# A change to a kernel

A Trainium2 kernel in raw Bass. Each change is traced through the code before it is run; then its result is given, and at the end why.

## The inputs

From the reference program:

~~~python
kernel_name = 'mk_adaln_d1_jaxref_r8_c0910b'
_drawn_inputs = setup_inputs
def setup_inputs(seed: int=0):
    np.random.seed(seed)
    _w = jnp.asarray
    def _L0_attn_setup():
        import jax, jax.numpy as jnp
        import numpy as np
        NUM_HEADS = 16
        BASE = 10000.0
        def _rope(t, cos_t, sin_t):
            k_max = t.shape[-1] // 2
            tr = t.reshape(*t.shape[:-1], k_max, 2)
            x0, x1 = (tr[..., 0], tr[..., 1])
            out = jnp.stack([cos_t * x0 - sin_t * x1, sin_t * x0 + cos_t * x1], axis=-1)
            return out.reshape(t.shape)
        key = jax.random.key(seed)
        ks = jax.random.split(key, 5)
        b, n, c = (4, 512, 128)
        return {'x': jax.random.normal(ks[0], (b, n, c), jnp.float32), 'W_qk': jax.random.normal(ks[1], (2 * c, c), jnp.float32) * 0.02, 'b_qk': jax.random.normal(ks[2], (2 * c,), jnp.float32) * 0.02, 'lepe_w': jax.random.normal(ks[3], (c, 1, 3), jnp.float32) * 0.1, 'lepe_b': jax.random.normal(ks[4], (c,), jnp.float32) * 0.02}
    _L0_attn_in = _L0_attn_setup()
    def _L0_ffn_setup():
        import jax, jax.numpy as jnp
        import numpy as np
        B, N, DIM = (2, 256, 128)
        HEADS, DIM_HEAD, EXPERTS = (8, 64, 8)
        SCALE = DIM_HEAD ** (-0.5)
        key = jax.random.key(seed)
        ks = jax.random.split(key, 6)
        dim_inner = HEADS * DIM_HEAD
        return {'x': jax.random.normal(ks[0], (B, N, DIM), jnp.float32), 'w_q': jax.random.normal(ks[1], (DIM, dim_inner), jnp.float32) * 0.02, 'w_k': jax.random.normal(ks[2], (DIM, dim_inner), jnp.float32) * 0.02, 'w_gate': jax.random.normal(ks[3], (DIM, HEADS * EXPERTS), jnp.float32) * 0.02, 'value_experts': jax.random.normal(ks[4], (EXPERTS, HEADS, DIM, DIM_HEAD), jnp.float32) * 0.02, 'output_experts': jax.random.normal(ks[5], (EXPERTS, HEADS, DIM_HEAD, DIM), jnp.float32) * 0.02}
    _L0_ffn_in = _L0_ffn_setup()
    _L0_c = _w((lambda *s: np.random.randn(*s).astype(np.float32) * 0.05)(4, 128))
    _L0_wmod = _w((lambda *s: np.random.randn(*s).astype(np.float32) * 0.05)(128, 6 * 128) * 128 ** (-0.5))
    _d = {'L0_attn_x': _L0_attn_in['x'], 'L0_attn_W_qk': _L0_attn_in['W_qk'], 'L0_attn_b_qk': _L0_attn_in['b_qk'], 'L0_attn_lepe_w': _L0_attn_in['lepe_w'], 'L0_attn_lepe_b': _L0_attn_in['lepe_b'], 'L0_ffn_w_q': _L0_ffn_in['w_q'], 'L0_ffn_w_k': _L0_ffn_in['w_k'], 'L0_ffn_w_gate': _L0_ffn_in['w_gate'], 'L0_ffn_value_experts': _L0_ffn_in['value_experts'], 'L0_ffn_output_experts': _L0_ffn_in['output_experts'], 'L0_c': _L0_c, 'L0_wmod': _L0_wmod}
    _x0 = _d['L0_attn_x']
    _d['L0_attn_x'] = jax.random.normal(jax.random.fold_in(jax.random.key(seed), 1), (4, 1024, 128), dtype=_x0.dtype)
    del _x0
    return _d
def setup_inputs(seed=0):
    import zlib
    import numpy as np
    out = dict(_drawn_inputs(seed))
    spreads = {}
    factors = {'L0_attn_W_qk': 8.0,
     'L0_attn_b_qk': 24.395,
     'L0_attn_lepe_b': 8.0,
     'L0_ffn_w_q': 8.0,
     'L0_ffn_w_k': 8.0,
     'L0_ffn_w_gate': 8.0,
     'L0_ffn_value_experts': 8.0,
     'L0_ffn_output_experts': 8.0}
    for name, (base, spread) in spreads.items():
        noise = np.random.default_rng([zlib.crc32(name.encode()), seed]).standard_normal(out[name].shape)
        drawn = base * np.exp(spread * noise) if base else spread * noise
        out[name] = jnp.asarray(drawn.astype(out[name].dtype))
    for name, factor in factors.items():
        out[name] = (out[name] * factor).astype(out[name].dtype)
    return out
~~~

## The kernel

This version passes the check below. Parts that the changes do not touch are left out, as marked.

~~~python
from contextlib import ExitStack
import numpy as np
import concourse.bass as bass
from concourse import mybir
B, N, C = 4, 1024, 128
T = N // 128
LH = 16
LD = C // LH
H, K, E = 8, 64, 8
HP = H // 2
EC = E * K // 128
SCALE = float(K) ** -0.5
EPS = 1e-5
MASKED = -1e30
SATURATED = 17.0
MOD_SA, MOD_CA, MOD_GA, MOD_SB, MOD_CB, MOD_GB = range(6)
CONSTS = {"ident": C, "rot": C, "rot_t": C, "same_head": C, "head_of": LH, "rank": E, "expert_of": EC,
          "causal": 128, "causal_t": 128, "row_of": H * 128}
KEPT = 7
CONST_AT = {n: sum(list(CONSTS.values())[:i]) for i, n in enumerate(CONSTS)}
MAX_ORDER = [4, 0, 5, 1, 6, 2, 7, 3]
KEY_ORDER = [0, 4, 1, 5, 2, 6, 3, 7]
HEAD_ORDER = [(what, n) for what, ns in (
# ... lines 24 to 28 left out
PROJECTED = [2, 3, 5, 7, 8, 8, 8, 8, 8]
VALUES_MAX = {(t, e): (h, n) for h, at in enumerate(
    (((4, 0), (4, 2), (4, 4), (4, 6), (5, 0), (5, 2), (5, 4), (5, 6)),
     ((6, 1), (6, 3), (6, 5), (6, 7), (7, 1), (7, 2), (7, 4), (7, 5)))) for n, (t, e) in enumerate(at)}
VALUES_ROW = {(6, 0): 0, (7, 7): 1}
P_AT = [128 * (T * j - j * (j - 1) // 2) for j in range(T + 1)]
SMALL_LOADS = 10
DVE_STEPS = 48
def adaln_block(nc, x, w_qk_t, b_q, b_k, lepe_w, lepe_b, w_q, w_k, w_gate, v_exp, o_exp, c_t, w_mod, consts, out):
    f32, bf16, u32, f32r = mybir.dt.float32, mybir.dt.bfloat16, mybir.dt.uint32, mybir.dt.float32r
    ALU, ACT, AX = mybir.AluOpType, mybir.ActivationFunctionType, mybir.AxisListType
    ctx = ExitStack()
    with ctx:
        def sb(name, shape, dt=f32):
            return ctx.enter_context(nc.sbuf_tensor(name, shape, dt))
        per_batch = {}
        def sem(name, per=0):
            made = ctx.enter_context(nc.semaphore(name))
            per_batch[id(made)] = per
            return made
        def own(h):
            return slice(K * (h % 2), K * (h % 2) + K)
        def other(h):
            return own(h + 1)
        def tiles(ap, w=C):
            return ap.rearrange("p (t c) -> p t c", c=w)
        small_loaded = sem("small_loaded")
        proj_loaded = sem("proj_loaded")
        silu_exp_ready = sem("silu_exp_ready")
        silu_ready = sem("silu_ready")
        mod_ps_ready = sem("mod_ps_ready")
        setup_ready = sem("setup_ready")
        wait_carried = sem("wait_carried")
        x_loaded = sem("x_loaded", 16)
        mod_picked = sem("mod_picked", 1)
        var_ready = sem("var_ready", 2)
        rstd_ready = sem("rstd_ready", 2)
        xn_ready = sem("xn_ready", 2 * T)
        xnT_ps = sem("xnT_ps", 2)
        hT_ready = sem("hT_ready", 1)
        h2T_ready = sem("h2T_ready", 1)
        hn_ps = sem("hn_ps", 1)
        hn_ready = sem("hn_ready", 1)
        q_ps = sem("q_ps", 1)
        k_ps = sem("k_ps", 1)
        qneg_ready = sem("qneg_ready", 1)
        kneg_ready = sem("kneg_ready", 1)
        qexp_ready = sem("qexp_ready", 1)
        kexp_ready = sem("kexp_ready", 1)
        qT_ready = sem("qT_ready", 1)
        k_ready = sem("k_ready", 1)
# ... lines 80 to 88 left out
        att_ps = sem("att_ps", 1)
# ... lines 90 to 95 left out
        logit_ps = sem("logit_ps", 1)
# ... lines 97 to 102 left out
        val_ps = sem("val_ps", T * E)
# ... lines 104 to 133 left out
        dve_step = sem("dve_step", DVE_STEPS)
# ... lines 135 to 137 left out
        def const(name, rows=128):
            at, tensor = CONST_AT[name], cst
            if at >= kept:
                at, tensor = at - kept, cst_once
            return tensor[0:rows, at:at + CONSTS[name]]
        ident = const("ident")
        wqk_sb = sb("wqk_sb", [C, 2 * C])
        bq_sb, bk_sb = sb("bq_sb", [C, 1]), sb("bk_sb", [1, C])
        bq1_sb, bqm_sb = sb("bq1_sb", [C, 1]), sb("bqm_sb", [C, 1])
        lw_sb, lb_sb = sb("lw_sb", [C, 3]), sb("lb_sb", [C, 1])
        wq_sb, wk_sb = sb("wq_sb", [C, H * K]), sb("wk_sb", [C, H * K])
        wg_sb = sb("wg_sb", [C, H * E])
        v_w = sb("v_w", [C, E, H * K])
        o_w = sb("o_w", [128, H * EC, C])
        cT_sb, sig_sb, silu_sb = sb("cT_sb", [C, B]), sb("sig_sb", [C, B]), sb("silu_sb", [C, B])
        mod_sb = sb("mod_sb", [C, 6, B])
        ga_row = sb("ga_row", [128, B, C])
        ident_b = sb("ident_b", [128, 128], bf16)
        causal_b, causal_tb = sb("causal_b", [128, 128], bf16), sb("causal_tb", [128, 128], bf16)
        row_of_b = sb("row_of_b", [H, H * 128], bf16)
        ones_sb = sb("ones_sb", [1, 128])
        half_sb = sb("half_sb", [128, T])
        x_sb, x1_sb = sb("x_sb", [128, T, C]), sb("x1_sb", [128, T, C])
        modb, gb_sb = sb("modb", [C, 6]), sb("gb_sb", [C, 1])
        stats, mv, ve = sb("stats", [128, T, 6]), sb("mv", [128, T, 2]), sb("ve", [128, T])
        rstd = sb("rstd", [128, T])
        p_sb = sb("p_sb", [128, 2, P_AT[T]])
        spare = p_sb[:, :, :].rearrange("p a n -> p (a n)")
        xn, att, x1_next = (tiles(spare[:, i * N:(i + 1) * N]) for i in range(3))
        conv, ke, qe, qT, kn = (spare[:, i * N:(i + 1) * N] for i in range(3, 8))
        lg, eq, mask = (spare[:, 4 * N + i * N // 2:4 * N + (i + 1) * N // 2].rearrange("p (t e) -> p t e", e=E)
                        for i in range(3))
        hT = sb("hT", [C, N + 2])
        h2T = sb("h2T", [C, N])
        selT = h2T[0:H, 0:N // 2].bitcast(bf16)
        v_sb = sb("v_sb", [128, T, H, K + 1])
        v_flat = v_sb[:, :, :, :].rearrange("p t h k -> p (t h k)")
        hn = v_flat[:, 0:T * (C + 1)].rearrange("p (t c) -> p t c", c=C + 1)
        yT, out_sb = v_flat[:, 2 * N:3 * N], tiles(v_flat[:, 3 * N:4 * N])
        o_sb = sb("o_sb", [128, T, H, K])
        qk = sb("qk", [128, 2, HP, N])
        q_hl, k_hh = sb("q_hl", [128, 3, N], f32r), sb("k_hh", [128, 3, N], f32r)
        q_hm, k_l1 = sb("q_hm", [128, 2, N], f32r), sb("k_l1", [128, 2, N], f32r)
        spread_all = qk[:, :, :, :].rearrange("p a h n -> p (a h) n")
        z, oT = spread_all[:, 0:4], spread_all[:, 4:8]
        wmod_sb, sign_sb = spread_all[:, 7, 0:6 * C], spread_all[:, 6, 0:B * C]
        cst_once = spread_all[:, 0:2, :].rearrange("p h n -> p (h n)")[:, 0:sum(CONSTS.values()) - kept]
        def wmod_view(m):
            return wmod_sb[:, m * C:(m + 1) * C]
        kv_sb, rkv_sb = sb("kv_sb", [C, C]), sb("rkv_sb", [C, C])
        kvz = sb("kvz", [C, C + LH])
        ksum = sb("ksum", [C, 1])
        den = sb("den", [128, T * LH])
        top, best, sel = sb("top", [128, T * H]), sb("best", [128, T * H]), sb("sel", [128, T * H])
        gate = sb("gate", [128, T * H])
        m8, mrow = sb("m8", [128, 2, T]), sb("mrow", [T, 2, 128], f32r)
        rden = sb("rden", [128, 2, 4])
        PS = ctx.enter_context(nc.psum_tensor("PS", [128, 8 * 512], f32))
        def bank(i, n=1):
            return PS[:, i * 512:(i + n) * 512]
        def max_slot(h, t):
            return bank(4 if h < 2 else 1, 2) if t >= 4 else bank(6 if h < 2 else 0)
        block = ctx.enter_context(nc.Block())
        class Counts:
            def __init__(self, eng, first=0):
                self.eng, self.held, self.start = eng, None, {}
                self.ahead = 0
                self.target = eng.alloc_register(f"{eng.engine.name}_target")
                for per in sorted({p for p in per_batch.values() if p}):
                    self.start[per] = eng.alloc_register(f"{eng.engine.name}_start_{per}")
                    eng.reg_mov(self.start[per], first * per)
            def __call__(self, sem, count):
                per = per_batch[id(sem)]
                count += any(sem is s for s in one_ahead.values()) + self.ahead * per
                assert count > 0
                if self.held != (per, count):
                    self.eng.reg_add(self.target, self.start[per], count)
                    self.held = (per, count)
                return self.target
            def next_batch(self):
                self.held = None
                for per, register in self.start.items():
                    self.eng.reg_add(register, register, per)
        @block.sync
        def _(sp):
            x_v = x.rearrange("b (t p) c -> b p t c", p=128)
            out_v = out.rearrange("b (t p) c -> b p t c", p=128)
            sp.dma_start(x_sb[:], x_v[0, :, :, :]).then_inc(x_loaded, 16)
            small = ((cT_sb[:], c_t), (wmod_sb, w_mod), (cst[:], consts[:, 0:kept]), (cst_once, consts[:, kept:]),
                     (wqk_sb[:], w_qk_t), (bq_sb[:], b_q), (bk_sb[:], b_k), (lw_sb[:], lepe_w), (lb_sb[:], lepe_b),
                     (wg_sb[:], w_gate))
            assert len(small) == SMALL_LOADS
            for dst, src in small:
                sp.dma_start(dst, src).then_inc(small_loaded, 16)
            for dst, src in ((wq_sb[:], w_q), (wk_sb[:], w_k), (v_w[:], v_exp), (o_w[:], o_exp)):
                sp.dma_start(dst, src).then_inc(proj_loaded, 16)
            upto = Counts(sp)
            sp.wait_ge(x1_ready, upto(x1_ready, 1))
            sp.dma_start(x_sb[:], x_v[1, :, :, :]).then_inc(x_loaded, 16)
            def batch(b, load_next):
                for h in range(H):
                    sp.wait_ge(maxrow_ready, upto(maxrow_ready, h + 1))
                    sp.dma_start(q_hm[other(h).start:other(h).start + 1, h % 2, :].bitcast(f32),
                                 mrow[:, h % 2, :].bitcast(f32)).then_inc(maxrow_in, 16)
                if load_next:
                    sp.wait_ge(x1_ready, upto(x1_ready, 2))
                    sp.dma_start(x_sb[:], x_v[b + 2, :, :, :]).then_inc(x_loaded, 16)
                sp.wait_ge(out_ready, upto(out_ready, 1))
                sp.dma_start(out_v[b, :, :, :], out_sb[:]).then_inc(out_stored, 16)
                upto.next_batch()
            with sp.Fori(0, B - 2) as b:
                batch(b, True)
            batch(B - 2, False)
            batch(B - 1, False)
            sp.wait_ge(out_stored, 16 * B + 1)
        @block.gpsimd
        def _(pool):
            upto = Counts(pool)
            def deviations():
                for k in range(2):
                    pool.wait_ge(var_ready, upto(var_ready, k + 1))
                    nc.gpsimd.tensor_tensor(rstd[:], ve[:], half_sb[:], ALU.pow).then_inc(rstd_ready, 1)
            def lower_keys(h):
                if h >= 2:
                    pool.wait_ge(k_lo_ready, upto(k_lo_ready, h))
                    pool.wait_ge(score_ps, upto(score_ps, T * (h - 1)))
                else:
                    pool.wait_ge(val_ready, upto(val_ready, T if h else 6))
                pool.wait_ge(k_hi_ready, upto(k_hi_ready, h + 1))
                nc.gpsimd.tensor_tensor(k_l1[own(h), h % 2, :], qk[own(h), 1, h // 2, :],
                                        k_hh[own(h), h % 3, :].bitcast(f32), ALU.subtract).then_inc(k_lo_ready, 1)
            def keep_x1():
                pool.wait_ge(x1_ready, upto(x1_ready, 1))
                pool.sem_inc(wait_carried, 1)
                nc.gpsimd.tensor_copy(x1_sb[:], x1_next).then_inc(x1_kept, 1)
            def batch(last):
                pool.wait_ge(gate_ready, upto(gate_ready, 1))
                for t in range(T):
                    if t == 6:
                        lower_keys(0)
                        pool.wait_ge(k_lo_ready, upto(k_lo_ready, 1))
                    pool.wait_ge(val_picked, upto(val_picked, (E - 1) * (t + 1)))
                    v_t = v_sb[:, t, :, 0:K]
                    g_t = gate[:, t * H:(t + 1) * H].unsqueeze(2).broadcast_to([128, H, K])
                    nc.gpsimd.tensor_tensor(v_t, v_t, g_t, ALU.mult).then_inc(val_ready, 1)
                for h in range(1, H):
                    lower_keys(h)
                if not last:
                    pool.wait_ge(k_lo_ready, upto(k_lo_ready, H))
                    upto.ahead = 1
                    deviations()
                    upto.ahead = 0
                    pool.wait_ge(out_ready, upto(out_ready, 1))
                    upto.ahead = 1
                    keep_x1()
                    upto.ahead = 0
                upto.next_batch()
            deviations()
            keep_x1()
            with pool.Fori(0, B - 1):
                batch(False)
            batch(True)
        @block.scalar
        def _(act):
            act.wait_ge(small_loaded, 16 * SMALL_LOADS)
            nc.scalar.activation(sig_sb[:], cT_sb[:], ACT.Exp, scale=-1.0).then_inc(silu_exp_ready, 1)
            act.wait_ge(setup_ready, 1)
            upto = Counts(act)
            def modulated():
                act.wait_ge(xnT_ps, upto(xnT_ps, 1))
                act.wait_ge(mod_picked, upto(mod_picked, 1))
                nc.scalar.activation(hT[:, 1:N + 1], bank(0, 2), ACT.Identity,
                                                      scale=modb[:, MOD_CA:MOD_CA + 1],
                                                      bias=modb[:, MOD_SA:MOD_SA + 1]).then_inc(hT_ready, 1)
                act.wait_ge(hT_ready, upto(hT_ready, 1))
                nc.scalar.activation(conv[:], hT[:, 1:N + 1], ACT.Identity,
                                                      scale=lw_sb[:, 1:2], bias=lb_sb[:]).then_inc(conv_mid, 1)
            def h_natural():
                act.wait_ge(hn_ps, upto(hn_ps, 1))
                nc.scalar.activation(hn[:, :, 0:C], tiles(bank(6, 2)), ACT.Copy).then_inc(hn_ready, 1)
            def exp_keys():
                act.wait_ge(k_ps, upto(k_ps, 1))
                nc.scalar.activation(ke, bank(6, 2), ACT.Relu, scale=-1.0).then_inc(kneg_ready, 1)
                act.wait_ge(kneg_ready, upto(kneg_ready, 1))
                nc.scalar.activation(ke, ke, ACT.Exp, scale=-1.0).then_inc(kexp_ready, 1)
            def exp_queries():
                act.wait_ge(q_ps, upto(q_ps, 1))
                nc.scalar.activation(qe, bank(6, 2), ACT.Relu, scale=-1.0, bias=bqm_sb[:]).then_inc(qneg_ready, 1)
                act.wait_ge(qneg_ready, upto(qneg_ready, 1))
                nc.scalar.activation(qe, qe, ACT.Exp, scale=-1.0).then_inc(qexp_ready, 1)
            def modulated_2():
                act.wait_ge(xnT_ps, upto(xnT_ps, 2))
                nc.scalar.activation(h2T[:], bank(6, 2), ACT.Identity,
                                                       scale=modb[:, MOD_CB:MOD_CB + 1],
                                                       bias=modb[:, MOD_SB:MOD_SB + 1]).then_inc(h2T_ready, 1)
            def double(h):
                act.wait_ge(oT_ps, upto(oT_ps, h // 2 + 1))
                if h >= 4:
                    act.wait_ge(z_ready, upto(z_ready, EC * (h - 3)))
                src = bank(2, 2)[K * (h % 2):K * (h % 2 + 1)]
                nc.scalar.activation(oT[0:K, h % 4, :], src, ACT.Copy)
                nc.scalar.activation(oT[K:2 * K, h % 4, :], src, ACT.Copy).then_inc(oT_ready, 1)
            def batch(last):
                def upper_parts(h, step):
                    q, k = qk[own(h), 0, h // 2, :], qk[own(h), 1, h // 2, :]
                    if step == 0:
                        if h >= 3:
                            act.wait_ge(score_ps, upto(score_ps, T * (h - 2)))
                        nc.scalar.activation(q_hl[own(h), h % 3, :], q, ACT.Copy).then_inc(q_hi_ready, 1)
                    elif step == 1:
                        nc.scalar.activation(k_hh[own(h), h % 3, :], k, ACT.Copy).then_inc(k_hi_ready, 1)
                    else:
                        nc.scalar.activation(k_hh[other(h), h % 3, :], k, ACT.Copy).then_inc(k_hh_ready, 1)
                def projected(t):
                    act.wait_ge(proj_ps, upto(proj_ps, t + 1))
                    nc.scalar.activation(qk[:, t % 2, t // 2, :], bank(4 + 2 * (t % 2), 2),
                                         ACT.Copy).then_inc(proj_ready, 1)
                projected(0)
                projected(1)
                act.wait_ge(top_ready, upto(top_ready, 1))
                nc.scalar.activation(gate[:], top[:], ACT.Exp, scale=-1.0).then_inc(topexp_ready, 1)
                act.wait_ge(out_stored, upto(out_stored, 0))
                for t in range(T):
                    act.wait_ge(val_ps, upto(val_ps, E * t + 1))
                    nc.scalar.activation(v_sb[:, t, :, 0:K], tiles(bank(E * t % 4), K), ACT.Copy).then_inc(val_first, 1)
                    for n in range(*PROJECTED[t:t + 2]):
                        projected(n)
                    if t == 1:
                        act.wait_ge(proj_ready, upto(proj_ready, 2))
                    if t in (1, 2):
                        for step in range(3):
                            upper_parts(t - 1, step)
                act.wait_ge(proj_ready, upto(proj_ready, 2 * HP))
                act.wait_ge(x1_kept, upto(x1_kept, 1))
                for h in range(H):
                    if h >= 2:
                        act.wait_ge(av_ps, upto(av_ps, 2 * (h - 1)))
                    for n, j in enumerate(KEY_ORDER):
                        act.wait_ge(score_ps, upto(score_ps, T * h + n + 1))
                        src = bank(3, 2)[:, 128 * j:N] if j < 4 else bank(5)[:, 128 * (j - 4):512]
                        nc.scalar.activation(p_sb[:, h % 2, P_AT[j]:P_AT[j + 1]], src, ACT.Exp,
                                             scale=SCALE).then_inc(prob_ready, 1)
                        if n in (1, 3, 5) and h + 2 < H:
                            upper_parts(h + 2, n // 2)
                        if h == H - 1 and n == 1:
                            act.wait_ge(selT_ps, upto(selT_ps, 1))
                            nc.scalar.activation(selT[:], bank(0, 2)[0:H], ACT.Copy).then_inc(selT_ready, 1)
                for what in (double, 0), (double, 1), modulated, h_natural, exp_keys, (double, 2), (double, 3), \
                        exp_queries, (double, 4), (double, 5), (double, 6), (double, 7), modulated_2:
                    if isinstance(what, tuple):
                        what[0](what[1])
                    elif not last:
                        upto.ahead = 1
                        what()
                        upto.ahead = 0
                act.wait_ge(z_used, upto(z_used, H * EC))
                act.wait_ge(gb_ready, upto(gb_ready, 1))
                nc.scalar.activation(yT, bank(0, 2), ACT.Copy, scale=gb_sb[:]).then_inc(yT_ready, 1)
                upto.next_batch()
            modulated()
            h_natural()
            exp_keys()
            exp_queries()
            modulated_2()
            with act.Fori(0, B - 1):
                batch(False)
            batch(True)
        @block.vector
        def _(dve):
            v = nc.vector
            steps = [0]
            for ahead in one_ahead.values():
                dve.sem_inc(ahead, 1)
            def link0(ins):
                steps[0] += 1
                ins.then_inc(dve_step, 1)
                dve.wait_ge(dve_step, steps[0])
# ... lines 415 to 440 left out
            def clamp(ap, sign):
                link0(v.tensor_scalar(sign, ap, 0.0, 2.0, ALU.is_ge, ALU.mult))
                link0(v.tensor_scalar(sign, sign, -1.0, None, ALU.add))
                link0(v.tensor_tensor(ap, ap, sign, ALU.mult))
                link0(v.tensor_scalar(ap, ap, 0.25, None, ALU.max))
                link0(v.tensor_tensor(ap, ap, sign, ALU.mult))
            clamp(mod_sb[:, MOD_GB, :], sign_sb[:, 0:B])
            clamp(ga_row[:].rearrange("p b c -> p (b c)"), sign_sb[:])
            v.memset(ve[:], 1.0).then_inc(setup_ready, 1)
            dve.wait_ge(setup_ready, 1)
            base = steps[0]
            upto = Counts(dve)
            links = [0]
            def link(ins):
                links[0] += 1
                ins.then_inc(dve_step, 1)
                dve.wait_ge(dve_step, upto(dve_step, base + links[0] - upto.ahead * DVE_STEPS))
            def variances(src):
                for t in range(T):
                    last = v.bn_stats(stats[:, t, :], src[:, t, :])
                link(last)
                dve.sem_inc(wait_carried, 1)
                for t in range(T):
                    last = v.bn_aggr(mv[:, t, :], stats[:, t, :])
                link(last)
                v.tensor_scalar(ve[:], mv[:, :, 1], EPS, None, ALU.add).then_inc(var_ready, 1)
            def normalised(src, k):
                dve.wait_ge(rstd_ready, upto(rstd_ready, k + 1))
                for t in range(T):
                    v.tensor_scalar(xn[:, t, :], src[:, t, :], mv[:, t, 0:1], rstd[:, t:t + 1],
                                                     ALU.subtract, ALU.mult).then_inc(xn_ready, 1)
            def first_norm(nb):
                link(v.tensor_copy(modb[:], mod_sb[:, :, bass.ds(nb, 1)].rearrange("p m b -> p (m b)")))
                dve.sem_inc(mod_picked, 1)
                dve.wait_ge(x_loaded, upto(x_loaded, 16))
                variances(x_sb)
            def first_norm_2():
                normalised(x_sb, 0)
            def h_ones():
                v.memset(hn[:, :, C:C + 1], 1.0)
            def keys():
                dve.wait_ge(kexp_ready, upto(kexp_ready, 1))
                v.scalar_tensor_tensor(kn, bank(6, 2), 1.0, ke, ALU.add, ALU.max).then_inc(k_ready, 1)
            def queries():
                dve.wait_ge(qexp_ready, upto(qexp_ready, 1))
                v.scalar_tensor_tensor(qT, bank(6, 2), bq1_sb[:], qe, ALU.add, ALU.max).then_inc(qT_ready, 1)
            def keys_values():
                dve.wait_ge(kv_ps, upto(kv_ps, 1))
                v.tensor_tensor(kv_sb[:], bank(6)[:, 0:C], const("same_head"), ALU.mult).then_inc(kv_ready, 1)
                link(v.tensor_copy(ksum[:], bank(6)[:, C:C + 1]))
                v.tensor_scalar(kvz[:, C:C + LH], const("head_of"), ksum[:], None, ALU.mult).then_inc(kmean_ready, 1)
            def rotated():
                dve.wait_ge(rkv_ps, upto(rkv_ps, 1))
                v.tensor_copy(rkv_sb[:], bank(7)[:, 0:C]).then_inc(rkv_ready, 1)
            def rotated_back():
                dve.wait_ge(rrkv_ps, upto(rrkv_ps, 1))
                v.tensor_copy(kvz[:, 0:C], bank(6)[:, 0:C]).then_inc(rrkv_ready, 1)
                dve.wait_ge(den_ps, upto(den_ps, 1))
                v.tensor_scalar(den[:], bank(7)[:, 0:T * LH], 1e-6, None, ALU.add).then_inc(den_ready, 1)
                dve.wait_ge(den_ready, upto(den_ready, 1))
                link(v.reciprocal(den[:], den[:]))
            def convolved():
                dve.wait_ge(conv_mid, upto(conv_mid, 1))
                link(v.scalar_tensor_tensor(conv[:], hT[:, 0:N], lw_sb[:, 0:1], conv[:], ALU.mult, ALU.add))
                v.scalar_tensor_tensor(conv[:], hT[:, 2:N + 2], lw_sb[:, 2:3], conv[:],
                                                          ALU.mult, ALU.add).then_inc(conv_ready, 1)
            def attended():
                dve.wait_ge(att_ps, upto(att_ps, 1))
                att_h = att[:].rearrange("p t (h d) -> p (t h) d", d=LD)
                v.tensor_tensor(att_h, tiles(bank(6, 2), LD), den[:].unsqueeze(2).broadcast_to([128, T * LH, LD]),
                                ALU.mult).then_inc(att_ready, 1)
            def residual():
                dve.wait_ge(conv_ps, upto(conv_ps, 1))
                link(v.tensor_tensor(att[:], att[:], tiles(bank(6, 2)), ALU.add))
            def residual_2(nb):
                link(v.tensor_tensor(att[:], att[:], ga_row[:, bass.ds(nb, 1), :].broadcast_to([128, T, C]), ALU.mult))
            def residual_3():
                v.tensor_tensor(x1_next[:], att[:], x_sb[:], ALU.add).then_inc(x1_ready, 1)
            def residual_stats():
                dve.wait_ge(x1_ready, upto(x1_ready, 1))
                variances(x1_next)
            def second_norm():
                normalised(x1_next, 1)
            def batch(b, last):
                dve.wait_ge(logit_ps, upto(logit_ps, 1))
                link(v.tensor_scalar(lg[:], tiles(bank(2), E), SATURATED, None, ALU.min))
                v.tensor_reduce(top[:], lg[:], AX.X, ALU.max).then_inc(top_ready, 1)
                dve.wait_ge(top_ready, upto(top_ready, 1))
                link(v.tensor_tensor(eq[:], lg[:], top[:].unsqueeze(2).broadcast_to([128, T * H, E]), ALU.is_equal))
                link(v.tensor_tensor(eq[:], eq[:], const("rank").unsqueeze(1).broadcast_to([128, T * H, E]), ALU.mult))
                link(v.tensor_reduce(best[:], eq[:], AX.X, ALU.max))
                v.tensor_scalar(sel[:], best[:], -1.0, float(E), ALU.mult, ALU.add)
                link(v.tensor_tensor(mask[:], eq[:], best[:].unsqueeze(2).broadcast_to([128, T * H, E]), ALU.is_equal))
# ... lines 534 to 536 left out
                def maxima(h, ns):
                    for n in ns:
                        t = MAX_ORDER[n]
                        dve.wait_ge(max_ps, upto(max_ps, T * h + n + 1))
                        v.tensor_reduce(m8[:, h % 2, t:t + 1], max_slot(h, t)[:, 0:128 * (t + 1)], AX.X, ALU.max).then_inc(max_ready, 1)
                def max_row(h):
                    dve.wait_ge(maxrow_ps, upto(maxrow_ps, h + 1))
                    if h >= 2:
                        dve.wait_ge(maxrow_in, upto(maxrow_in, 16 * (h - 1)))
                    v.tensor_scalar(mrow[:, h % 2, :], max_slot(h, 0)[0:T, 0:128], -1.0, None,
                                                         ALU.mult).then_inc(maxrow_ready, 1)
                def lower_queries(h):
                    dve.wait_ge(q_hi_ready, upto(q_hi_ready, h + 1))
                    v.tensor_tensor(q_hl[other(h), h % 3, :], qk[own(h), 0, h // 2, :],
                                    q_hl[own(h), h % 3, :].bitcast(f32), ALU.subtract).then_inc(q_lo_ready, 1)
                def upper_queries(h):
                    if h >= 2:
                        dve.wait_ge(score_ps, upto(score_ps, T * (h - 1)))
                    v.tensor_copy(q_hm[own(h), h % 2, :], q_hl[own(h), h % 3, :].bitcast(f32)).then_inc(q_hm_ready, 1)
                for t in range(T):
# ... lines 557 to 561 left out
                    for e in range(1, E):
                        dve.wait_ge(val_ps, upto(val_ps, E * t + e + 1))
                        dve.sem_inc(wait_carried, 1)
                        pick = mask[:, t * H:(t + 1) * H, e:e + 1].bitcast(u32).broadcast_to([128, H, K])
# ... lines 566 to 623 left out
                    v.scalar_tensor_tensor(z[:, n % 4, :], bank(4, 2), const("expert_of")[:, c:c + 1], oT[:, h % 4, :],
                                           ALU.is_equal, ALU.mult).then_inc(z_ready, 1)
                    if n == 2:
                        heads_out(H - 1, 1)
                    if not last:
                        upto.ahead = 1
                        for step in between.get(n, ()):
                            step()
                        upto.ahead = 0
                dve.wait_ge(y_ps, upto(y_ps, 1))
                dve.wait_ge(x1_kept, upto(x1_kept, 1))
                v.tensor_tensor(out_sb, x1_sb[:], tiles(bank(2, 2)), ALU.add).then_inc(out_ready, 1)
                if not last:
                    assert links[0] == DVE_STEPS, links[0]
                upto.next_batch()
            first_norm(0)
            first_norm_2()
            h_ones()
            keys()
            queries()
            keys_values()
            rotated()
            convolved()
            rotated_back()
            attended()
            residual()
            residual_2(0)
            residual_3()
            residual_stats()
            second_norm()
            base, links[0] = base + links[0], 0
            with dve.Fori(0, B - 1) as b:
                batch(b, False)
            links[0] = 0
            batch(B - 1, True)
        @block.tensor
        def _(pe):
            mm = nc.tensor.matmul
            pe.wait_ge(silu_ready, 1)
            for m in range(6):
                mm(bank(0)[:, m * B:(m + 1) * B], wmod_view(m), silu_sb[:], start=True, stop=True)
# ... lines 665 to 669 left out
            upto = Counts(pe)
            def transpose_tiles(first, src, signal, width=128, waits=None):
                for t in range(T):
                    if waits:
                        waits(t)
                    last = nc.tensor.transpose(bank(first, 2)[0:width, t * 128:(t + 1) * 128], src(t), ident)
                last.then_inc(signal, 1)
            def x_turned():
                transpose_tiles(0, lambda t: xn[:, t, :], xnT_ps,
                                waits=lambda t: pe.wait_ge(xn_ready, upto(xn_ready, t + 1)))
            def h_turned():
                pe.wait_ge(hT_ready, upto(hT_ready, 1))
                transpose_tiles(6, lambda t: hT[:, 1 + t * 128:1 + (t + 1) * 128], hn_ps)
            def keys():
                pe.wait_ge(hn_ready, upto(hn_ready, 1))
                for i in range(2):
                    mm(bank(6 + i), ones_sb[:], bk_sb[:].unsqueeze(1).broadcast_to([1, 4, C]), start=True, stop=True)
                    for t in range(4):
                        n = 4 * i + t
                        last = mm(bank(6 + i)[:, t * C:(t + 1) * C], hT[:, 1 + n * 128:1 + (n + 1) * 128],
                                  wqk_sb[:, C:2 * C], start=False, stop=True, skip_group_check=True)
                last.then_inc(k_ps, 1)
            def queries():
                pe.wait_ge(k_ready, upto(k_ready, 1))
                for i in range(2):
                    last = mm(bank(6 + i), wqk_sb[:, 0:C], hT[:, 1 + i * 512:1 + (i + 1) * 512], start=True, stop=True)
                last.then_inc(q_ps, 1)
            def keys_values():
                pe.wait_ge(qT_ready, upto(qT_ready, 1))
                for t in range(T):
                    last = mm(bank(6)[:, 0:C + 1], kn[:, t * C:(t + 1) * C], hn[:, t, :], start=t == 0, stop=t == T - 1)
                last.then_inc(kv_ps, 1)
            def rotated():
                pe.wait_ge(kv_ready, upto(kv_ready, 1))
                mm(bank(7)[:, 0:C], const("rot_t"), kv_sb[:], start=True, stop=True).then_inc(rkv_ps, 1)
            def rotated_back():
                pe.wait_ge(rkv_ready, upto(rkv_ready, 1))
                pe.wait_ge(kmean_ready, upto(kmean_ready, 1))
                mm(bank(6)[:, 0:C], const("rot"), rkv_sb[:], start=True, stop=True).then_inc(rrkv_ps, 1)
                for t in range(T):
                    last = mm(bank(7)[:, t * LH:(t + 1) * LH], qT[:, t * 128:(t + 1) * 128], kvz[:, C:C + LH],
                              start=True, stop=True)
                last.then_inc(den_ps, 1)
            def attended():
                pe.wait_ge(rrkv_ready, upto(rrkv_ready, 1))
                pe.wait_ge(den_ready, upto(den_ready, 1))
                for t in range(T):
                    last = mm(bank(6, 2)[:, t * C:(t + 1) * C], qT[:, t * 128:(t + 1) * 128], kvz[:, 0:C],
                              start=True, stop=True)
                last.then_inc(att_ps, 1)
            def conv_turned():
                pe.wait_ge(conv_ready, upto(conv_ready, 1))
                pe.wait_ge(att_ready, upto(att_ready, 1))
                transpose_tiles(6, lambda t: conv[:, t * 128:(t + 1) * 128], conv_ps)
            def x1_turned():
                transpose_tiles(6, lambda t: xn[:, t, :], xnT_ps,
                                waits=lambda t: pe.wait_ge(xn_ready, upto(xn_ready, T + t + 1)))
            def projection(t):
                if t >= 2:
                    pe.wait_ge(proj_ready, upto(proj_ready, t - 1))
                w = (wq_sb, wk_sb)[t % 2][:, t // 2 * 128:(t // 2 + 1) * 128]
                for i in range(2):
                    last = mm(bank(4 + 2 * (t % 2) + i), w, h2T[:, i * 512:(i + 1) * 512], start=True, stop=True)
                last.then_inc(proj_ps, 1)
            def batch(last_batch):
                def max_tile(h, n):
# ... lines 736 to 750 left out
                    mm(dst[:, w - 128:w], ident_b[:], causal_b[:], start=False, stop=True,
                                       skip_group_check=True).then_inc(max_ps, 1)
                def max_row(h):
                    pe.wait_ge(max_ready, upto(max_ready, T * (h + 1)))
                    if h == 1:
                        pe.wait_ge(maxrow_in, upto(maxrow_in, 16))
                    nc.tensor.transpose(max_slot(h, 0)[0:T, 0:128], m8[:, h % 2, :], ident).then_inc(maxrow_ps, 1)
# ... lines 758 to 795 left out
                for t in range(T):
                    for e in range(E):
                        n = E * t + e
                        if n == 2:
                            pe.wait_ge(top_ready, upto(top_ready, 1))
                        if n >= 4:
                            t4, e4 = divmod(n - 4, E)
                            if e4:
                                pe.wait_ge(val_picked, upto(val_picked, (E - 1) * t4 + e4))
                            else:
                                pe.wait_ge(val_first, upto(val_first, t4 + 1))
                        mm(bank(n % 4), h2T[:, t * 128:(t + 1) * 128], v_w[:, e, :],
                                          start=True, stop=True).then_inc(val_ps, 1)
                        if e == 1:
                            for n in range(*PROJECTED[t:t + 2]):
                                projection(n)
                        if VALUES_MAX.get((t, e)) == (0, 0):
                            pe.wait_ge(proj_ready, upto(proj_ready, 2 * HP))
                        if (t, e) in VALUES_MAX:
                            max_tile(*VALUES_MAX[t, e])
                        if (t, e) in VALUES_ROW:
                            max_row(VALUES_ROW[t, e])
# ... lines 818 to 838 left out
                def turn_pair(h):
                    if h:
                        pe.wait_ge(oT_ready, upto(oT_ready, h))
                    pe.wait_ge(o_ready, upto(o_ready, 2 * (h + 2)))
                    transpose_tiles(2, lambda t: o_sb[:, t, h:h + 2, :].rearrange("p h k -> p (h k)"), oT_ps)
                def spread_experts(h):
                    if h:
                        pe.wait_ge(z_ready, upto(z_ready, EC * h))
                    for i in range(2):
                        last = mm(bank(4 + i), row_of_b[:, h * 128:(h + 1) * 128], selT[:, i * 512:(i + 1) * 512],
                                  start=True, stop=True)
                    last.then_inc(selB_ps, 1)
# ... lines 851 to 885 left out
                if not last_batch:
                    upto.ahead = 1
                    pe.wait_ge(h2T_ready, upto(h2T_ready, 1))
                    projection(0)
                    upto.ahead = 0
# ... lines 891 to 895 left out
                    upto.ahead = 0
                upto.next_batch()
            for step in (x_turned, h_turned, keys, queries, keys_values, rotated, rotated_back, attended, conv_turned,
                         x1_turned):
                step()
            pe.wait_ge(h2T_ready, upto(h2T_ready, 1))
            pe.wait_ge(proj_loaded, 16 * 4)
            projection(0)
            projection(1)
            with pe.Fori(0, B - 1):
                batch(False)
            batch(True)
def constants():
    p = np.arange(128)
    theta = (np.float32(1.0) / np.float32(10000.0) ** (np.arange(C // 2, dtype=np.float32) / np.float32(C // 2)))
    cos, sin = np.cos(theta.astype(np.float32)), np.sin(theta.astype(np.float32))
    rot = np.zeros((C, C), np.float32)
    even = 2 * np.arange(C // 2)
    rot[even, even], rot[even, even + 1], rot[even + 1, even], rot[even + 1, even + 1] = cos, -sin, sin, cos
# ... lines 915 to 926 left out
def kernel(L0_attn_x, L0_attn_W_qk, L0_attn_b_qk, L0_attn_lepe_w, L0_attn_lepe_b, L0_ffn_w_q, L0_ffn_w_k,
# ... lines 928 to 936 left out
        w_q=L0_ffn_w_q, w_k=L0_ffn_w_k, w_gate=L0_ffn_w_gate,
        v_exp=np.asarray(L0_ffn_value_experts).transpose(2, 0, 1, 3).reshape(C, E, H * K),
        o_exp=np.asarray(L0_ffn_output_experts).reshape(EC, 2, H, K, C).transpose(1, 3, 2, 0, 4).reshape(
            128, H * EC, C),
# ... lines 941 to 944 left out
    aps = {n: nc.dram_tensor(n, a.shape, mybir.dt.from_np(a.dtype), kind="ExternalInput").ap()
           for n, a in arrays.items()}
    out = nc.dram_tensor("out", (B, N, C), mybir.dt.float32, kind="ExternalOutput").ap()
# ... lines 948 to 950 left out
~~~

## The check

Each version is built for the chip and then run in the instruction-level simulator with its race detector on. The run must end, and the outputs must be finite and agree with the reference within bounds. A version can fail by a data race, a semaphore race, a deadlock, NaN or inf, wrong values, a read of memory that it has not written, or a refusal by the build. The simulator fills memory that was never written with NaN and refuses most reads of bytes that still belong to an earlier tile.

## Change 1, to the kernel above

~~~diff
--- before.py
+++ after.py
@@ -41,6 +41,9 @@
     with ctx:
         def sb(name, shape, dt=f32):
             return ctx.enter_context(nc.sbuf_tensor(name, shape, dt))
+        def in_one_place(name, shape, dt, name_2, shape_2, dt_2):
+            at = -(-nc.sbuf_base // 32) * 32
+            return sb(name, shape, dt), nc.alloc_sbuf_tensor_at(name_2, shape_2, dt_2, offset=at)
         per_batch = {}
         def sem(name, per=0):
             made = ctx.enter_context(nc.semaphore(name))
@@ -58,6 +61,7 @@
         silu_ready = sem("silu_ready")
         mod_ps_ready = sem("mod_ps_ready")
         setup_ready = sem("setup_ready")
+        v_hi_ready = sem("v_hi_ready")
         wait_carried = sem("wait_carried")
         x_loaded = sem("x_loaded", 16)
         mod_picked = sem("mod_picked", 1)
@@ -67,6 +71,10 @@
         xnT_ps = sem("xnT_ps", 2)
         hT_ready = sem("hT_ready", 1)
         h2T_ready = sem("h2T_ready", 1)
+        h2_hi_ready = sem("h2_hi_ready", 1)
+        h2_lo_ready = sem("h2_lo_ready", 1)
+        v_loaded_again = sem("v_loaded_again", 16)
+        v_lo_ready = sem("v_lo_ready", E)
         hn_ps = sem("hn_ps", 1)
         hn_ready = sem("hn_ready", 1)
         q_ps = sem("q_ps", 1)
@@ -147,7 +155,7 @@
         lw_sb, lb_sb = sb("lw_sb", [C, 3]), sb("lb_sb", [C, 1])
         wq_sb, wk_sb = sb("wq_sb", [C, H * K]), sb("wk_sb", [C, H * K])
         wg_sb = sb("wg_sb", [C, H * E])
-        v_w = sb("v_w", [C, E, H * K])
+        v_hi = sb("v_hi", [C, E, H * K], f32r)
         o_w = sb("o_w", [128, H * EC, C])
         cT_sb, sig_sb, silu_sb = sb("cT_sb", [C, B]), sb("sig_sb", [C, B]), sb("silu_sb", [C, B])
         mod_sb = sb("mod_sb", [C, 6, B])
@@ -161,15 +169,16 @@
         modb, gb_sb = sb("modb", [C, 6]), sb("gb_sb", [C, 1])
         stats, mv, ve = sb("stats", [128, T, 6]), sb("mv", [128, T, 2]), sb("ve", [128, T])
         rstd = sb("rstd", [128, T])
-        p_sb = sb("p_sb", [128, 2, P_AT[T]])
+        p_sb, p_rounded = in_one_place("p_sb", [128, 2, P_AT[T]], f32, "p_rounded", [128, 2, P_AT[T]], f32r)
         spare = p_sb[:, :, :].rearrange("p a n -> p (a n)")
         xn, att, x1_next = (tiles(spare[:, i * N:(i + 1) * N]) for i in range(3))
         conv, ke, qe, qT, kn = (spare[:, i * N:(i + 1) * N] for i in range(3, 8))
-        lg, eq, mask = (spare[:, 4 * N + i * N // 2:4 * N + (i + 1) * N // 2].rearrange("p (t e) -> p t e", e=E)
+        lg, eq, mask = (spare[:, 3 * N + i * N // 2:3 * N + (i + 1) * N // 2].rearrange("p (t e) -> p t e", e=E)
                         for i in range(3))
         hT = sb("hT", [C, N + 2])
-        h2T = sb("h2T", [C, N])
-        selT = h2T[0:H, 0:N // 2].bitcast(bf16)
+        selT_all, h2_hi = in_one_place("selT_all", [128, 2 * N], bf16, "h2_hi", [C, N], f32r)
+        h2T, h2_lo, selT = spare[:, 0:N], p_rounded[:, 0, N:2 * N], selT_all[0:H, 0:N]
+        v_again, v_lo = (p[:, 1, 0:E * H * K].rearrange("p (e n) -> p e n", e=E) for p in (p_sb, p_rounded))
         v_sb = sb("v_sb", [128, T, H, K + 1])
         v_flat = v_sb[:, :, :, :].rearrange("p t h k -> p (t h k)")
         hn = v_flat[:, 0:T * (C + 1)].rearrange("p (t c) -> p t c", c=C + 1)
@@ -181,6 +190,7 @@
         spread_all = qk[:, :, :, :].rearrange("p a h n -> p (a h) n")
         z, oT = spread_all[:, 0:4], spread_all[:, 4:8]
         wmod_sb, sign_sb = spread_all[:, 7, 0:6 * C], spread_all[:, 6, 0:B * C]
+        v_once = spread_all[:, 2:6].rearrange("p h n -> p (h n)").rearrange("p (e n) -> p e n", e=E)
         cst_once = spread_all[:, 0:2, :].rearrange("p h n -> p (h n)")[:, 0:sum(CONSTS.values()) - kept]
         def wmod_view(m):
             return wmod_sb[:, m * C:(m + 1) * C]
@@ -229,16 +239,21 @@
             assert len(small) == SMALL_LOADS
             for dst, src in small:
                 sp.dma_start(dst, src).then_inc(small_loaded, 16)
-            for dst, src in ((wq_sb[:], w_q), (wk_sb[:], w_k), (v_w[:], v_exp), (o_w[:], o_exp)):
+            for dst, src in ((wq_sb[:], w_q), (wk_sb[:], w_k), (v_once, v_exp), (o_w[:], o_exp)):
                 sp.dma_start(dst, src).then_inc(proj_loaded, 16)
             upto = Counts(sp)
+            sp.wait_ge(att_ps, upto(att_ps, 1))
+            sp.dma_start(v_again, v_exp).then_inc(v_loaded_again, 16)
             sp.wait_ge(x1_ready, upto(x1_ready, 1))
             sp.dma_start(x_sb[:], x_v[1, :, :, :]).then_inc(x_loaded, 16)
-            def batch(b, load_next):
+            def batch(b, load_next, again):
                 for h in range(H):
                     sp.wait_ge(maxrow_ready, upto(maxrow_ready, h + 1))
                     sp.dma_start(q_hm[other(h).start:other(h).start + 1, h % 2, :].bitcast(f32),
                                  mrow[:, h % 2, :].bitcast(f32)).then_inc(maxrow_in, 16)
+                if again:
+                    sp.wait_ge(att_ps, upto(att_ps, 2))
+                    sp.dma_start(v_again, v_exp).then_inc(v_loaded_again, 16)
                 if load_next:
                     sp.wait_ge(x1_ready, upto(x1_ready, 2))
                     sp.dma_start(x_sb[:], x_v[b + 2, :, :, :]).then_inc(x_loaded, 16)
@@ -246,17 +261,21 @@
                 sp.dma_start(out_v[b, :, :, :], out_sb[:]).then_inc(out_stored, 16)
                 upto.next_batch()
             with sp.Fori(0, B - 2) as b:
-                batch(b, True)
-            batch(B - 2, False)
-            batch(B - 1, False)
+                batch(b, True, True)
+            batch(B - 2, False, True)
+            batch(B - 1, False, False)
             sp.wait_ge(out_stored, 16 * B + 1)
         @block.gpsimd
         def _(pool):
             upto = Counts(pool)
-            def deviations():
-                for k in range(2):
-                    pool.wait_ge(var_ready, upto(var_ready, k + 1))
-                    nc.gpsimd.tensor_tensor(rstd[:], ve[:], half_sb[:], ALU.pow).then_inc(rstd_ready, 1)
+            def deviation(k):
+                pool.wait_ge(var_ready, upto(var_ready, k + 1))
+                nc.gpsimd.tensor_tensor(rstd[:], ve[:], half_sb[:], ALU.pow).then_inc(rstd_ready, 1)
+            def lower_values(experts):
+                pool.wait_ge(v_loaded_again, upto(v_loaded_again, 16))
+                for e in experts:
+                    nc.gpsimd.tensor_tensor(v_lo[:, e, :], v_again[:, e, :], v_hi[:, e, :].bitcast(f32),
+                                            ALU.subtract).then_inc(v_lo_ready, 1)
             def lower_keys(h):
                 if h >= 2:
                     pool.wait_ge(k_lo_ready, upto(k_lo_ready, h))
@@ -285,15 +304,21 @@
                 if not last:
                     pool.wait_ge(k_lo_ready, upto(k_lo_ready, H))
                     upto.ahead = 1
-                    deviations()
+                    deviation(0)
+                    lower_values(range(E // 2))
+                    deviation(1)
+                    lower_values(range(E // 2, E))
                     upto.ahead = 0
                     pool.wait_ge(out_ready, upto(out_ready, 1))
                     upto.ahead = 1
                     keep_x1()
                     upto.ahead = 0
                 upto.next_batch()
-            deviations()
+            deviation(0)
+            deviation(1)
             keep_x1()
+            pool.wait_ge(v_hi_ready, 1)
+            lower_values(range(E))
             with pool.Fori(0, B - 1):
                 batch(False)
             batch(True)
@@ -327,9 +352,11 @@
                 nc.scalar.activation(qe, qe, ACT.Exp, scale=-1.0).then_inc(qexp_ready, 1)
             def modulated_2():
                 act.wait_ge(xnT_ps, upto(xnT_ps, 2))
-                nc.scalar.activation(h2T[:], bank(6, 2), ACT.Identity,
+                nc.scalar.activation(h2T, bank(6, 2), ACT.Identity,
                                                        scale=modb[:, MOD_CB:MOD_CB + 1],
                                                        bias=modb[:, MOD_SB:MOD_SB + 1]).then_inc(h2T_ready, 1)
+                act.wait_ge(h2T_ready, upto(h2T_ready, 1))
+                nc.scalar.activation(h2_hi[:], h2T, ACT.Copy).then_inc(h2_hi_ready, 1)
             def double(h):
                 act.wait_ge(oT_ps, upto(oT_ps, h // 2 + 1))
                 if h >= 4:
@@ -398,6 +425,8 @@
             h_natural()
             exp_keys()
             exp_queries()
+            act.wait_ge(proj_loaded, 16 * 4)
+            nc.scalar.activation(v_hi[:], v_once, ACT.Copy).then_inc(v_hi_ready, 1)
             modulated_2()
             with act.Fori(0, B - 1):
                 batch(False)
@@ -521,6 +550,9 @@
                 variances(x1_next)
             def second_norm():
                 normalised(x1_next, 1)
+            def lower_h2():
+                dve.wait_ge(h2_hi_ready, upto(h2_hi_ready, 1))
+                v.tensor_tensor(h2_lo, h2T, h2_hi[:].bitcast(f32), ALU.subtract).then_inc(h2_lo_ready, 1)
             def batch(b, last):
                 dve.wait_ge(logit_ps, upto(logit_ps, 1))
                 link(v.tensor_scalar(lg[:], tiles(bank(2), E), SATURATED, None, ALU.min))
@@ -630,6 +662,10 @@
                         for step in between.get(n, ()):
                             step()
                         upto.ahead = 0
+                if not last:
+                    upto.ahead = 1
+                    lower_h2()
+                    upto.ahead = 0
                 dve.wait_ge(y_ps, upto(y_ps, 1))
                 dve.wait_ge(x1_kept, upto(x1_kept, 1))
                 v.tensor_tensor(out_sb, x1_sb[:], tiles(bank(2, 2)), ALU.add).then_inc(out_ready, 1)
@@ -651,6 +687,7 @@
             residual_3()
             residual_stats()
             second_norm()
+            lower_h2()
             base, links[0] = base + links[0], 0
             with dve.Fori(0, B - 1) as b:
                 batch(b, False)
@@ -804,8 +841,14 @@
                                 pe.wait_ge(val_picked, upto(val_picked, (E - 1) * t4 + e4))
                             else:
                                 pe.wait_ge(val_first, upto(val_first, t4 + 1))
-                        mm(bank(n % 4), h2T[:, t * 128:(t + 1) * 128], v_w[:, e, :],
-                                          start=True, stop=True).then_inc(val_ps, 1)
+                        if t == 0:
+                            pe.wait_ge(v_lo_ready, upto(v_lo_ready, e + 1))
+                            if e == 0:
+                                pe.wait_ge(h2_lo_ready, upto(h2_lo_ready, 1))
+                        hi, lo = (part[:, t * 128:(t + 1) * 128] for part in (h2_hi, h2_lo))
+                        mm(bank(n % 4), lo, v_hi[:, e, :], start=True, stop=False)
+                        mm(bank(n % 4), hi, v_hi[:, e, :], start=False, stop=False)
+                        mm(bank(n % 4), hi, v_lo[:, e, :], start=False, stop=True).then_inc(val_ps, 1)
                         if e == 1:
                             for n in range(*PROJECTED[t:t + 2]):
                                 projection(n)
~~~

### Trace

1. The diff in order.
- `in_one_place`: two tensors at one 32-byte-rounded SBUF base.
- Semaphores: `v_hi_ready` (once), `h2_hi_ready`, `h2_lo_ready` (per 1), `v_loaded_again` (per 16), `v_lo_ready` (per 8).
- `v_w` becomes `v_hi` (f32r). `p_sb` gains the alias `p_rounded`. `lg, eq, mask` move from 4N to 3N. `selT_all` and `h2_hi` share 4 KiB. `h2T`, `h2_lo`, `v_again` and `v_lo` lie in `p_sb`. `v_once` lies in `qk`.
- SP: loads `v_once`, then reloads `v_again` after `att_ps`.
- Pool: `deviation(k)` split, `lower_values` added.
- ACT: copies to `h2_hi` and, once, `v_hi`.
- DVE: `lower_h2`, at start-up and at each batch tail but the last.
- PE: three matmuls per value tile in `bank(n % 4)`, with waits at t = 0.

2. Addresses, in fp32 elements. `P_AT[8]` = 128·(64−28) = 4608, so slot 0 is 0..4608 and slot 1 is 4608..9216. `xn` and `h2T` share 0..1024; `att` and `h2_lo` share 1024..2048; `x1_next` has 2048..3072. `conv` has 3072..4096, now shared by `lg` (3072..3584) and `eq` (3584..4096). `mask` is 4096..4608, inside `ke`. `v_again`/`v_lo` are 4608..8704, over half of `ke`, all of `qe`, `qT`, `kn`, and 512 elements beyond. `mask` ends exactly where `v_lo` begins.

3. Does the `v_again` DMA land on live data? SP first waits for `att_ps`, 1 at start and batch start + 2 in a batch: 2, 3, 4 for b = 0, 1, 2, matching one early increment plus one ahead per batch. `attended` is the last reader of `qT`. `kn` was read by the earlier `keys_values` matmuls; the Trainium skill (TensorE: Matmul & The Clock Gate) says matmuls start and complete in program order. `ke` was read by DVE before `k_ready`, `qe` before `qT_ready`, and PE waits for both. For 8192..8704 the older data is head 7's probabilities, read by PE matmuls. Their exact position is in omitted code, but `kn` and `qT` are already written into the same slot ahead of this DMA, and the chain to `att_ps` covers those writes.

4. `v_loaded_again`: the first wait is 16; ahead in batch b it is 16b + 32. One DMA adds 16, and the next is issued only after a later `att_ps`, behind PE waits on `v_lo_ready`, themselves behind the Pool wait. Two loads never overlap on the semaphore. The full 16 is required, so all data has landed.

5. Is `v_hi` ready for Pool? ACT waits `proj_loaded` 64, all four loads, then copies `v_once` and signals. Pool waits `v_hi_ready` 1 before its first `lower_values`; `v_hi` never changes afterwards. `v_once` is `qk` rows 2..5: 4·1024 = 8·512, shape correct. `cst_once` needs 1280 elements in rows 0..1, `sign_sb` is row 6, `wmod_sb` row 7. The first overwrite of row 4 is `projected(1)` on ACT itself, after the copy and after ACT's own wait on `h2T_ready` in `modulated_2`; rows 2, 3 and 5 follow later in projections by the same engine. No collision.

6. `v_lo` overwrites `v_again` in place, same element positions, 4 bytes each, each Pool core on its own partitions. Expert e is written before increment e + 1. PE waits `upto(v_lo_ready, e + 1)` at t = 0: 1..8 in batch 0, 9..16 in batch 1, 25..32 in batch 3. Pool issues 8 initially and 8 ahead in each of three batches, 32 in all. Later t reuse experts already waited for.

7. Can Pool's new order stall? `deviation(0)` gives `rstd`, then the chain `xn`, `hT`, keys, queries, `attended`, `att_ps`. None needs `lower_values`. SP issues its eight `maxrow` DMAs first, as PE proceeds through the scores; SP then issues the load. `deviation(1)` follows and its consumers come later. At start-up `keep_x1` comes before the `v_hi_ready` wait, whose ACT producer needs only the loads and `exp_queries`. No cycle.

8. `h2T` over `xn`: `modulated_2` waits `xnT_ps` 2, raised by the last `x1_turned` transpose, hence all `xn` reads are done. ACT then waits `h2T_ready` before copying to `h2_hi`, so the same-engine read is fenced. DVE waits `h2_hi_ready`, then writes `h2_lo` over `att`, last read by DVE in `residual_3`, followed by a wait on `x1_ready`. PE waits `h2_lo_ready` at n = 0.

9. Does `h2_hi` overwrite `selT` too early? `selT` is read by `spread_experts`, whose late calls are omitted. Its previous bytes were rows 0..7 of `h2T`, written by the first activation of `modulated_2`. The new write is the following activation, fenced behind the first. The point of overwrite moves later, so the printed lines introduce no earlier write. In the other direction ACT writes `selT` after `selT_ps` and head 7's first two score tiles, beyond all value matmuls and beyond `lower_h2`'s read.

10. Do head 0's probabilities overwrite live `h2T`, `h2_lo` or `mask`? ACT waits `proj_ready` 8, so the projections have read `h2T`; logits precede `top_ready`. The last value matmul is n = 63 in bank 3. `score_tile` is omitted, but key 0 of head 0 fills banks 3 and 4, and DVE's pick of n = 63 reads bank 3 and `mask` in the same selection. PSUM reuse therefore already demands that pick finished before the score whose `score_ps` releases ACT. The positions over `mask` (j = 5, 6, 7) come at n = 3, 5, 7, later still. `h2_lo` is read by the same preceding value matmuls. Slot 1 waits for head 1.

11. Do `lg`, `eq`, `mask` hit something at batch start? `conv` was read by `conv_turned`, and DVE waited `conv_ps`; `ke` was consumed by DVE. `x1_next`, possibly still copied by Pool, is disjoint at 2048..3072. Safe.

12. Value group: `start=True`, then two `start=False`, the last stopping and signalling; 512 columns, one bank. The slot waits precede all three. hi·hi + lo·hi + hi·lo drops only lo·lo. Both operands are f32r, written under f32r names by ACT, DVE or Pool; SBUF operands suit Pool.

13. DVE's `lower_h2` precedes `y_ps`. It depends on ACT `modulated_2`, which comes after the `double` calls and needs z results already issued. PE's visible wait is `h2T_ready`, raised before it. ACT's later `z_used` wait is behind it. No loop appears. `links` are unchanged, so 48 stands.

14. Space: 16 KiB replaces 16 KiB, 4 KiB replaces 4 KiB; only rounding is added. The behaviour of `nc.sbuf_base` and `alloc_sbuf_tensor_at` is not visible; the rounded offset rests on it.

15. The riskiest new access is the 2 MiB `v_again` DMA into slot 1, closed by `sp.wait_ge(att_ps, upto(att_ps, 2))`; next is `mask` in slot 0, closed through the reuse of bank 3. No fault emerges, so a pass is forecast, with residual doubt on aliasing and omitted PE lines.

Verdict before the run: it passes the check (chance of passing: 80 in 100).

### Result

The version failed with a data race.

~~~text
PsumBankConflict: PSUM bank conflict (core 0): DVE READ(PS) and the earlier PE WRITE(PS) both use PSUM bank 2, partitions 0-31, and nothing orders them: the earlier instruction is PE instruction #1218 and engine DVE is only synchronized with PE instructions through #1208.
Prior Instruction I-3554 :  PE Matmult out=[dt.float32@PS_set+1472:[[4096, 128], [1, 64]]] in=[dt.float32@wg_sb_set:[[64, 128], [1, 64]], dt.float32@p_sb_set+896:[[9216, 128], [1, 128]]] start_tensor_calc=True stop_tensor_calc=True tile_size=(128, 128) tile_position=(0, 0)  update:S[logit_ps]++1
Current Instruction I-1415 : DVE TensorScalarPtr wait:S[logit_ps]>=R[DVE_DVE_target] out=[dt.float32@p_sb_set+3072:[[9216, 128], [1, 512]]] in=[dt.float32@PS_set+1024:[[4096, 128], [1, 512]], 17] op0=AluOpType.min reverse0=False op1=AluOpType.bypass reverse1=False apply_transpose=False is_tensor_scalar_addr=False is_scalar_tensor_tensor=False is_tensor_tensor_scan=False negate_second_output=False  update:S[dve_step]++1
~~~

## Trying a fix

The DVE read of bank 2, carrying `logit_ps>=R[DVE_DVE_target]`, is unordered after PE #1218, the write that raises `logit_ps`; DVE is synchronized only through #1208. `Counts.__call__` omits `reg_add` when `held` matches. The added start-up `lower_h2()` ends with `upto(h2_hi_ready, 1)`, leaving (1, 1), likely also the key of the batch's first `upto(logit_ps, 1)`. The Fori body is traced once, so that wait gets no `reg_add`. Pass one is right; pass two reuses the previous tail's `upto(x1_kept, 1)`, likely 1 where 2 is due. `next_batch` clears `held` only at the body's end. Formerly `second_norm` left (2, 2). A repair must recompute the target inside the loop, so clear `held` before `dve.Fori`. ACT enters with per 1 against `proj_ps`, SP likewise against `maxrow_ready`, both likely per 8; Pool's (16, 16) differs from `gate_ready`. PE's waits before its loop are unchanged.

~~~diff
--- before.py
+++ after.py
@@ -690,4 +690,5 @@
             lower_h2()
             base, links[0] = base + links[0], 0
+            upto.held = None
             with dve.Fori(0, B - 1) as b:
                 batch(b, False)
~~~

With `held` cleared, the body's first DVE wait emits its own `reg_add`, so each pass waits for its own `logit_ps` increment before reading bank 2. No semaphore count, `links` total or memory size changes; the only addition is a register operation. The remaining risk is a second fault hidden behind this early stop: the `v_again` reload in later batches, the overlaps in `p_sb`, or left-out PE waits. The chains traced for those hold, so a pass is likely. Chance of passing: 85 in 100.

The patched version passed the check.

The pass confirms that recomputing DVE's target inside the loop removes the `logit_ps` fault, and no second fault appeared. The run also passes through the loop openings of the other engines, which the patch leaves alone; it was not a run on a chip. It cures the fault, gives up no overlap or part of the change, and adds no wait. The counts per batch of `logit_ps` and `h2_hi_ready` are printed as 1; that neither is in `one_ahead`, the counts of `proj_ps`, `maxrow_ready` and `gate_ready`, and the value left by `x1_kept` rest on left-out lines. PE's `Counts` also enters its loop with (1, 1), and its first wait is unprinted, but the kernel before change 1 entered with the same key and passed.

## Why change 1 failed

The rule comes from the printed code: a register target set before a runtime loop serves only the first trip. On later trips a first wait without its own `reg_add` uses what the end of the body left in the register. That must be the value then due, or the first wait must emit a `reg_add` under `if self.held != (per, count):`. A tail whose last `upto` is made with `ahead = 1`, the same per-batch count and the same base count leaves the right value; DVE's tail ends with `ahead = 0` and does not. Before the change the prologue's last key differed from the body's first, and that difference alone protected the `logit_ps` wait.

A chip could be harmed: the Trainium skill (PSUM — Partial Sum Buffer) gives an error and wrong read data for a TensorE write and VectorE read overlapping in one bank and quadrant; without overlap, what the previous batch left in bank 2 could be read instead of the logits.

The trace in hindsight. Step 13 examined `lower_h2` for loops and `links` only, and never asked what its `upto(h2_hi_ready, 1)` leaves in `held` for the first wait of `batch`. Step 11 called the batch start safe without testing the `logit_ps` wait. Steps 3, 4 and 6 used `upto` as a pure function of batch and count; no step visited the condition that decides whether `reg_add` is emitted.

Listing the last key before each loop beside the first key inside it would have shown the match on DVE. ACT's opening wait on `proj_ps` differs, because eight projections per batch raise it. PE's opening cannot be read from the page, since its first batch wait is unprinted; the patched version leaves it as it was and passed. In step 15 "No fault emerges" was false, and its ranking of the `v_again` DMA as riskiest missed the changed wait.

To carry over. When a build-time cache decides whether a register update is emitted, compare at each runtime loop the last call before it with the first call inside it. Where they match, check that the end of the body leaves in the register the value that the next trip's first wait needs. Repeat this whenever a change alters the last call before the loop, the first call inside it or the last call of its body.
